# A change to a kernel

A Trainium2 kernel in raw Bass. Each change is traced through the code before it is run; then its result is given, and at the end why.

## The inputs

From the reference program:

~~~python
kernel_name = 'mk_xattn_ffn_d2_seqx_r8_9e6200'
~~~

The reference program's inputs, by name, type and shape:

~~~text
x: float32 [16, 256, 128]
ctx_512: float32 [16, 64, 64]
L0_xattn_Wk: float32 [128, 128]
L0_xattn_bk: float32 [128]
L0_xattn_Wq: float32 [128, 128]
L0_xattn_bq: float32 [128]
L0_xattn_Wv: float32 [128, 128]
L0_xattn_bv: float32 [128]
L0_xattn_Wck: float32 [64, 128]
L0_xattn_bck: float32 [128]
L0_xattn_Wcq: float32 [128, 128]
L0_xattn_bcq: float32 [128]
L0_xattn_Wcv: float32 [64, 128]
L0_xattn_bcv: float32 [128]
L0_xattn_Wp: float32 [128, 128]
L0_xattn_bp: float32 [128]
L0_ffn_w1_w: float32 [512, 128]
L0_ffn_w1_s: float32 [512]
L0_ffn_w2_w: float32 [512, 128]
L0_ffn_w2_s: float32 [512]
L0_ffn_h1_w: float32 [512, 512]
L0_ffn_h1_s: float32 [512]
L0_ffn_h2_w: float32 [512, 512]
L0_ffn_h2_s: float32 [512]
L0_ffn_w3_w: float32 [128, 512]
L0_ffn_w3_s: float32 [128]
L1_xattn_ln1_g: float32 [128]
L1_xattn_ln1_b: float32 [128]
L1_xattn_ln2_g: float32 [128]
L1_xattn_ln2_b: float32 [128]
L1_xattn_a1_wq: float32 [16, 128, 32]
L1_xattn_a1_wk: float32 [16, 128, 32]
L1_xattn_a1_wv: float32 [16, 128, 32]
L1_xattn_a1_li1_w: float32 [512, 128]
L1_xattn_a1_li1_b: float32 [128]
L1_xattn_a1_lnx_g: float32 [128]
L1_xattn_a1_lnx_b: float32 [128]
L1_xattn_a1_lny_g: float32 [128]
L1_xattn_a1_lny_b: float32 [128]
L1_xattn_a1_ln3_g: float32 [128]
L1_xattn_a1_ln3_b: float32 [128]
L1_xattn_a1_li2_w: float32 [128, 512]
L1_xattn_a1_li2_b: float32 [512]
L1_xattn_a1_li3_w: float32 [512, 128]
L1_xattn_a1_li3_b: float32 [128]
L1_xattn_a2_wq: float32 [16, 128, 32]
L1_xattn_a2_wk: float32 [16, 64, 32]
L1_xattn_a2_wv: float32 [16, 64, 32]
L1_xattn_a2_li1_w: float32 [512, 128]
L1_xattn_a2_li1_b: float32 [128]
L1_xattn_a2_lnx_g: float32 [128]
L1_xattn_a2_lnx_b: float32 [128]
L1_xattn_a2_lny_g: float32 [64]
L1_xattn_a2_lny_b: float32 [64]
L1_xattn_a2_ln3_g: float32 [128]
L1_xattn_a2_ln3_b: float32 [128]
L1_xattn_a2_li2_w: float32 [128, 512]
L1_xattn_a2_li2_b: float32 [512]
L1_xattn_a2_li3_w: float32 [512, 128]
L1_xattn_a2_li3_b: float32 [128]
L1_ffn_gate_w: float32 [8, 128]
L1_ffn_gate_b: float32 [8]
L1_ffn_w1: float32 [8, 128, 512]
L1_ffn_b1: float32 [8, 512]
L1_ffn_w2: float32 [8, 512, 128]
L1_ffn_b2: float32 [8, 128]
~~~

## The kernel

This version passes the check below. Parts that the changes do not touch are left out, as marked.

~~~python
from contextlib import ExitStack, contextmanager
import numpy as np
import concourse.bass as bass
from concourse import mybir
from concourse.alu_op_type import AluOpType as ALU
F32 = mybir.dt.float32
F16 = mybir.dt.float16
BF16 = mybir.dt.bfloat16
U32 = mybir.dt.uint32
I32 = mybir.dt.int32
ACT = mybir.ActivationFunctionType
X = mybir.AxisListType.X
P = 128
B, T, C, CC, TC = 16, 256, 128, 64, 64
TILES = B * T // P
H = 16
HID = 512
K4 = HID // P
# ... lines 19 to 22 left out
CAP = 640
CT = CAP // P
HALF = CAP // 2
ROW = C + 1
class Prog:
    def __init__(self, nc, ctx, io):
        self.nc, self.ctx, self.io = nc, ctx, io
        self.turn = 0
    def sb(self, name, shape, dt=F32, ctx=None):
        return (ctx or self.ctx).enter_context(self.nc.sbuf_tensor(name, shape, dt))
    def sem(self, name):
        return self.nc.alloc_semaphore(name)
    def fence(self):
        self.nc.all_engine_barrier()
    @contextmanager
    def phase(self):
        before = self.nc.snapshot_sems()
# ... lines 40 to 53 left out
def constants(pr):
    nc = pr.nc
    pr.ident = pr.sb("ident", [P, P])
    pr.ident16 = pr.sb("ident16", [P, P], F16)
    pr.identb = pr.sb("identb", [P, P], BF16)
    pr.hide_later = pr.sb("hide_later", [P, 4, P], BF16)
    pr.quadrant = pr.sb("quadrant", [P, 4])
    pr.pow_half = pr.sb("pow_half", [P, 8])
    pr.pow_one = pr.sb("pow_one", [P, 8])
    pr.ones = pr.sb("ones", [P, P])
    s = pr.ctx.enter_context(nc.semaphore("const"))
# ... lines 65 to 71 left out
    for m in (pr.ident, pr.ident16, pr.identb):
        nc.gpsimd.affine_select(out=m[:, :], in_=m[:, :], compare_op=ALU.not_equal, fill=1.0, base=0,
                                pattern=[[-1, P]], channel_multiplier=1).then_inc(s, 1)
    nc.gpsimd.affine_select(out=pr.hide_later[:, :, :], in_=pr.hide_later[:, :, :], compare_op=ALU.is_ge,
                            fill=NEG, base=0, pattern=[[0, 4], [-1, P]], channel_multiplier=1).then_inc(s, 1)
    nc.gpsimd.wait_ge(s, 11)
    sq = pr.ctx.enter_context(nc.semaphore("const_q"))
# ... lines 79 to 83 left out
class LayerNorm:
    def __init__(self, pr, name, tiles, mem, twice=False):
        self.nc, self.tiles, self.twice = pr.nc, tiles, twice
        self.stat = pr.sb(name + "_stat", [P, tiles, 6], F32, mem)
        self.mv = pr.sb(name + "_mv", [P, tiles, 2], F32, mem)
        self.tmp = pr.sb(name + "_tmp", [P, 3, tiles], F32, mem)
        self.rstd = pr.sb(name + "_rstd", [P, tiles], F32, mem)
        self.pow_half, self.pow_one = pr.pow_half, pr.pow_one
        self.stats_done, self.aggr_done = pr.sem(name + "_stats"), pr.sem(name + "_aggr")
        self.var_ready, self.rstd_ready = pr.sem(name + "_var"), pr.sem(name + "_rstd")
        self.pow_done = pr.sem(name + "_pow")
    def vector_stats(self, n, src, rows=P):
        v, tiles = self.nc.vector, self.tiles
        mv = self.mv[0:rows]
        for t in range(tiles):
            inst = v.bn_stats(self.stat[0:rows, t, :], src[:, t, :])
        inst.then_inc(self.stats_done, 1)
        v.wait_ge(self.stats_done, n + 1)
        for t in range(tiles):
            inst = v.bn_aggr(mv[:, t, :], self.stat[0:rows, t, :])
        inst.then_inc(self.aggr_done, 1)
        v.wait_ge(self.aggr_done, n + 1)
        v.tensor_scalar(self.tmp[0:rows, 0, :], mv[:, :, 1], EPS, None, ALU.add).then_inc(self.var_ready, 1)
    def gpsimd_rstd(self, n, rows=P):
        g = self.nc.gpsimd
        mv, tmp, r = self.mv[0:rows], self.tmp[0:rows], self.rstd[0:rows, :]
        half, minus = self.pow_half[0:rows, 0:self.tiles], self.pow_one[0:rows, 0:self.tiles]
        g.wait_ge(self.var_ready, n + 1)
        if not self.twice:
            g.tensor_tensor(r, tmp[:, 0, :], half, ALU.pow).then_inc(self.rstd_ready, 1)
            return
        g.tensor_tensor(tmp[:, 1, :], tmp[:, 0, :], minus, ALU.pow)
        g.tensor_tensor(r, tmp[:, 0, :], half, ALU.pow).then_inc(self.pow_done, 1)
        g.wait_ge(self.pow_done, 4 * n + 1)
        g.tensor_tensor(tmp[:, 2, :], mv[:, :, 1], tmp[:, 1, :], ALU.mult).then_inc(self.pow_done, 1)
        g.wait_ge(self.pow_done, 4 * n + 2)
        g.tensor_scalar(tmp[:, 2, :], tmp[:, 2, :], EPS, None, ALU.add).then_inc(self.pow_done, 1)
        g.wait_ge(self.pow_done, 4 * n + 3)
        g.tensor_tensor(tmp[:, 1, :], tmp[:, 2, :], half, ALU.pow).then_inc(self.pow_done, 1)
        g.wait_ge(self.pow_done, 4 * n + 4)
        g.tensor_tensor(r, r, tmp[:, 1, :], ALU.mult).then_inc(self.rstd_ready, 1)
    def vector_normalise(self, n, out, src, rows=P):
        v = self.nc.vector
        v.wait_ge(self.rstd_ready, n + 1)
        for t in range(self.tiles):
            inst = v.tensor_scalar(out[:, t, :], src[:, t, :], self.mv[0:rows, t, 0:1],
                                   self.rstd[0:rows, t:t + 1], ALU.subtract, ALU.mult)
        return inst
class Weights:
    def __init__(self, pr, mem, tag):
        self.pr, self.mem, self.tag, self.tiles, self.loads = pr, mem, tag, {}, []
        self.sem = pr.sem(tag + "_w")
    def add(self, name, shape, *pairs):
        m = self.tiles[name] = self.pr.sb(f"{self.tag}_w_{name}", shape, F32, self.mem)
        self.loads += [(m[...] if part is None else part(m), source) for part, source in pairs]
    def start(self):
        for to, source in self.loads:
            self.pr.load(to, source, self.sem)
    def arrived(self, engine):
        engine.wait_ge(self.sem, 16 * len(self.loads))
    def __getitem__(self, name):
        return self.tiles[name]
class Ring:
    def __init__(self, size):
        self.size, self.uses, self.place, self.drain = size, [], {}, {}
        self.drained = {"a": 0, "v": 0}
    def add(self, use, engine):
        self.place[use] = len(self.uses)
        self.uses.append(use)
        self.drained[engine] += 1
        self.drain[use] = engine, self.drained[engine]
    def slot(self, use):
        return self.place[use] % self.size
    def full(self, use):
        return self.place[use] + 1
# ... lines 159 to 165 stand in the diff
    SCALE = 1.0 / float(np.sqrt(D))
    U, M, NV = 10, 8, 5
    wload = pr.sem("l0a_w")
    Wcat = pr.sb("a_wcat", [P, 4, C], F32, mem)
    bcat = pr.sb("a_bcat", [P, 4, C], F32, mem)
    Wctx = pr.sb("a_wctx", [CC, 2, C], F32, mem)
# ... lines 172 to 174 left out
    for i, x in enumerate("q cq k v".split()):
        pr.load(Wcat[:, i, :], io["L0_xattn_W" + x], wload)
        pr.load(bcat[:, i, :], io["L0_xattn_b" + x].partition_broadcast(P), wload)
    for i, x in enumerate("ck cv".split()):
        pr.load(Wctx[:, i, :], io["L0_xattn_W" + x], wload)
        pr.load(bctx[:, i, :], io["L0_xattn_b" + x].partition_broadcast(P), wload)
        pr.load(bp[:, i, :], io["L0_xattn_bp"].partition_broadcast(P), wload)
    pr.load(Wp[:, :], io["L0_xattn_Wp"], wload)
    z = [pr.sb(f"a_z{i}", [P, 2, C], F32, mem) for i in range(2)]
    zT = [pr.sb(f"a_zT{i}", [P, T], F32, mem) for i in range(2)]
    ctx2 = [pr.sb(f"a_ctx2{i}", [CC, P], F32, mem) for i in range(2)]
    qf = [pr.sb(f"a_qf{i}", [P, 3, C], F32, mem) for i in range(2)]
    kcf = pr.sb("a_kcf", [CC, C], F32, mem)
    tok = pr.sb("a_tok", [P, 2, 3, H, W], F16, mem)
    kctok = pr.sb("a_kctok", [CC, H, W], F16, mem)
    QT = [pr.sb(f"a_QT{i}", [P, 2, G, T], F16, mem) for i in range(3)]
    KT = [pr.sb(f"a_KT{i}", [P, G, T], F16, mem) for i in range(3)]
    KcT = [pr.sb(f"a_KcT{i}", [P, G, TC], F16, mem) for i in range(3)]
    V = [pr.sb(f"a_V{i}", [P, 2, H, W], F32, mem) for i in range(3)]
    Vc = [pr.sb(f"a_Vc{i}", [P, 2, 4, 2, W // 2], F32, mem) for i in range(3)]
    nm = pr.sb("a_nm", [P, 2, 4, 2, G], F16, mem)
    nmT = pr.sb("a_nmT", [W, T], F16, mem)
# ... lines 197 to 205 left out
    cleared = [*(m[...] for m in V + Vc), tok[:, :, :, :, NM:], kctok[:, :, NM:]]
    for i, m in enumerate(cleared):
        (nc.gpsimd if i < 3 else nc.vector).memset(m, 0.0).then_inc(s0, 1)
    nc.vector.wait_ge(s0, len(cleared))
    for i in range(3):
        nc.vector.memset(V[i][:, :, :, D:D + 1], 1.0)
        for a in range(2):
            nc.vector.memset(Vc[i][TC * a:TC * a + TC, :, :, a, D:D + 1], 1.0)
# ... lines 214 to 220 stand in the diff
    z_ready, ctx_ready, high, khigh, low = (pr.sem("a_" + x) for x in ("z", "ctx", "high", "khigh", "low"))
    pro_full, pro_a, pro_v = (pr.sem("a_pro_" + x) for x in ("full", "a", "v"))
    max_full, max_done, nm_placed = pr.sem("a_max_full"), pr.sem("a_max"), pr.sem("a_nm_placed")
# ... lines 224 to 229 left out
    FIRST, LAST = -4, B + 1
    def batches(n, u, slots):
        pairs = [(part, *divmod(U * n + u - slot, U)) for part, slot in slots.items()]
        return [(part, batch) for part, batch, rest in pairs if rest == 0 and 0 <= batch < B]
# ... lines 234 to 243 left out
    maxima = [("late", 1, 0), ("late", 0, 0), ("late", 1, 1), ("late", 0, 1), ("early", 1, 0), ("early", 0, 0),
# ... lines 245 to 247 left out
    def tensor_drained(use):
        engine, count = ring.drain[use]
        if engine == "a":
# ... lines 251 to 253 left out
    def tensor_projection(use):
# ... lines 255 to 258 left out
        if kind == "z":
            nc.tensor.wait_ge(z_ready, n + 1)
            for t in range(2):
                inst = nc.tensor.transpose(bank[:, t * P:t * P + P], z[n % 2][:, t, :], pr.ident[:, :])
        elif kind in ("qk0", "qk1"):
# ... lines 264 to 269 stand in the diff
            nc.tensor.wait_ge(ctx_ready, n + 1)
            inst = nc.tensor.matmul(bank[:, 0:C], ctx2[n % 2][:, :], Wctx[:, kind == "cv", :], start=True, stop=True)
        elif kind == "v":
# ... lines 273 to 275 left out
        elif kind in ("q0", "q1"):
            t = int(kind[1])
            nc.tensor.wait_ge(low, 3 * n + t + 1)
            for a in range(2):
                for g in range(G):
                    to = (a * G + g) * P
                    inst = nc.tensor.transpose(bank.bitcast(F16)[:, to:to + P], tok[:, t, a, 4 * g:4 * g + 4, :].rearrange("p h w -> p (h w)"),
                                               pr.ident16[:, :])
        elif kind == "k":
            for g in range(G):
                for t in range(2):
                    to = (g * 2 + t) * P
                    inst = nc.tensor.transpose(bank.bitcast(F16)[:, to:to + P], tok[:, t, 2, 4 * g:4 * g + 4, :].rearrange("p h w -> p (h w)"),
                                               pr.ident16[:, :])
        elif kind == "kc":
            nc.tensor.wait_ge(low, 3 * n + 3)
# ... lines 292 to 301 left out
        inst.then_inc(pro_full, 1)
# ... lines 303 to 328 left out
    def tensor_scores(n, u):
# ... lines 330 to 344 left out
        else:
            for g in range(G):
                for i in range(2):
                    r, half = rows(2 * (u - 8) + i), slice(TC * (g % 2), TC * (g % 2) + TC)
# ... lines 349 to 415 left out
    def tensor_program():
        for n in range(FIRST, LAST + 1):
            for u in range(U):
                if 0 <= n < B:
# ... lines 420 to 422 left out
                if u in (3, 5, 7, 9) and 0 <= n < B:
                    tensor_values(n, u // 2 - 1)
                if u == 1 and 0 <= n - 1 < B:
                    tensor_values(n - 1, G)
                for use in projections(n, u):
                    tensor_projection(use)
# ... lines 429 to 434 stand in the diff
                nc.vector.wait_ge(pro_full, ring.full(("z", n - 2)))
            ln.vector_normalise(n, z[n % 2], src).then_inc(z_ready, 1)
    def vector_max(n, m):
# ... lines 438 to 440 left out
        if m == 0 and n:
            nc.vector.wait_ge(pro_full, ring.full(("nm", n - 1)))
        if kind == "late":
            out, groups = nm[:, 1, pe, 0, 2 * pair:2 * pair + 2], 2
        elif kind == "early":
# ... lines 446 to 455 left out
    def vector_projection(use):
        kind, n = use
        bank = bank_of(use)
# ... lines 459 to 464 stand in the diff
                                    bcat[:, 0:3, :].rearrange("p a c -> p (a c)"), ALU.add).then_inc(pro_v, 1)
        elif kind == "ck":
            if n:
                nc.vector.wait_ge(low, 3 * n)
            nc.vector.tensor_tensor(kcf[:, :], bank[0:TC, 0:C], bctx[0:TC, 0, :], ALU.add).then_inc(pro_v, 1)
# ... lines 470 to 473 left out
        elif kind == "cv":
            for a in range(2):
                half = slice(TC * a, TC * a + TC)
                heads = lambda m: m[half, :].rearrange("p (j i a d) -> p i a j d", j=4, a=2, d=D)
                for i in range(2):
                    inst = nc.vector.tensor_tensor(Vc[n % 3][half, i, :, a, 0:D], heads(bank[:, 0:C])[:, i, a, :, :],
# ... lines 480 to 506 left out
    def vector_program():
        for n in range(FIRST, LAST + 1):
            for u in range(U):
                for m, batch in batches(n, u, MAXIMA):
                    vector_max(batch, m)
                for use in projections(n, u):
                    if DRAIN[use[0]] == "v":
# ... lines 514 to 519 stand in the diff
        nc.scalar.wait_ge(pro_full, ring.full(use))
        bank16 = bank.bitcast(F16)
        if kind == "z":
            nc.scalar.activation(zT[n % 2][:, :], bank[:, 0:T], ACT.Copy).then_inc(pro_a, 1)
        elif kind in ("q0", "q1"):
            t = int(kind[1])
            nc.scalar.activation(QT[n % 3][:, :, :, t * P:t * P + P].rearrange("p a g t -> p (a g) t"),
                                 bank16[:, :].rearrange("p (a t) -> p a t", t=P), ACT.Copy).then_inc(pro_a, 1)
        elif kind == "k":
            nc.scalar.activation(KT[n % 3][:, :, :].rearrange("p g t -> p (g t)"), bank16[:, :], ACT.Copy).then_inc(pro_a, 1)
        elif kind == "kc":
            nc.scalar.activation(KcT[n % 3][:, :, :].rearrange("p g t -> p (g t)"), bank16[:, 0:G * TC],
                                 ACT.Copy).then_inc(pro_a, 1)
        elif kind == "nm":
            if n:
                nc.scalar.wait_ge(nm_placed, 64 * n)
            nc.scalar.activation(nmT[:, :], bank16[0:W, 0:T], ACT.Copy).then_inc(pro_a, 1)
        else:
            nc.scalar.activation(yT[:, :], bank[:, 0:T], ACT.Copy).then_inc(pro_a, 1)
    def scalar_high(n, t):
# ... lines 540 to 542 left out
        nc.scalar.activation(qtok[:, :, 0:3:2, :], q8.unsqueeze(2).to_broadcast([P, 2 * H, 2, D]),
                             ACT.Copy).then_inc(high, 1)
# ... lines 545 to 555 left out
    def scalar_values(n, use):
        nc.scalar.wait_ge(av_done, NV * n + (2, 4, 5)[use])
        if use == 0 and n >= 2:
            nc.scalar.wait_ge(pro_full, ring.full(("e2", n - 2)))
        nc.scalar.activation(ysT[n % 2][:, use, :], psum[:, 4 + use % 2, :], ACT.Copy).then_inc(ys_ready, 1)
    def scalar_program():
        for n in range(FIRST, LAST + 1):
            for u in range(U):
                if 0 <= n < B:
# ... lines 565 to 568 left out
                    scalar_high(batch, t)
                for use in projections(n, u):
                    if DRAIN[use[0]] == "a":
                        scalar_projection(use)
# ... lines 573 to 578 stand in the diff
        if t < 2:
            nc.gpsimd.wait_ge(pro_v, ring.drain[(f"qk{t}", n)][1])
            ktok = quarters(tok[:, t, 2, :, :].rearrange("p h w -> p (h w)"))
            k8, n_rows = qf[t][:, 2, :].rearrange("p (h d) -> p h d", d=D), P
        else:
            nc.gpsimd.wait_ge(pro_v, ring.drain[("ck", n)][1])
            ktok = quarters(kctok[:, :, :].rearrange("p h w -> p (h w)"))
            k8, n_rows = kcf[:, :].rearrange("p (h d) -> p h d", d=D), TC
        nc.gpsimd.tensor_copy(ktok[:, :, 0:2, :], k8.unsqueeze(2).to_broadcast([n_rows, H, 2, D])).then_inc(khigh, 1)
        if t < 2:
            nc.gpsimd.wait_ge(high, 2 * n + t + 1)
            qtok = quarters(tok[:, t, 0:2, :, :].rearrange("p a h w -> p (a h w)"))
            q8 = qf[t][:, 0:2, :].rearrange("p a (h d) -> p (a h) d", d=D)
            nc.gpsimd.tensor_tensor(qtok[:, :, 1, :], q8, qtok[:, :, 0, :], ALU.subtract)
        nc.gpsimd.wait_ge(khigh, 3 * n + t + 1)
        nc.gpsimd.tensor_tensor(ktok[:, :, 2, :], k8, ktok[:, :, 0, :], ALU.subtract).then_inc(low, 1)
    def gpsimd_select(n, u):
# ... lines 596 to 598 left out
        nc.gpsimd.affine_select(out=diagonal, in_=diagonal, compare_op=ALU.is_ge, fill=0.0, base=0,
                                pattern=[[0, 4], [1, P]], channel_multiplier=-1).then_inc(sel_done, 1)
    def gpsimd_program():
        for n in range(FIRST, LAST + 1):
            for u in range(U):
                if u < 8 and 0 <= n < B:
                    gpsimd_select(n, u)
                for _, batch in batches(n, u, {0: -33}):
                    ln.gpsimd_rstd(batch)
                for _, batch in batches(n, u, {0: -24}):
# ... lines 609 to 614 stand in the diff
            for j in range(4):
                nc.sync.dma_start(QT[n % 3][W * j + NM:W * j + NM + 1, :, :, :],
                                  nmT[8 * j:8 * j + 8, :]).then_inc(nm_placed, 16)
    tensor_program()
    vector_program()
    scalar_program()
# ... lines 621 to 657 stand in the diff
    SLOTS = 16
    CLOSE = spread(5, 0.27, 0.6, SLOTS)
    PRO = spread(1, 0.7, 1.0, SLOTS)
    NORM = spread(2, 0.18, 0.98, SLOTS)
# ... lines 662 to 664 left out
    def tensor_product(n, u):
# ... lines 666 to 678 left out
        if u < 8:
            m = u // 2
            if u == 0:
                nc.tensor.wait_ge(zT_low, n + 1)
# ... lines 683 to 696 left out
    def tensor_prologue(n):
        bank = psum[:, 0, :]
        nc.tensor.wait_ge(z_ready, n + 1)
        if n:
            nc.tensor.wait_ge(zT_low, n)
        for t in range(4):
            inst = nc.tensor.transpose(bank[:, t * P:t * P + P], z[n % 2][:, t, :], pr.ident[:, :])
        inst.then_inc(pro_full, 1)
# ... lines 705 to 713 left out
        to = slice(t * P, t * P + P)
# ... lines 715 to 733 left out
    def vector_gated(n, m):
# ... lines 735 to 739 left out
        nc.vector.scalar_tensor_tensor(whole[m % 2][:, :], bank, w["w2_s"][:, m:m + 1], gate[m % 2][:, :],
                                       ALU.mult, ALU.mult).then_inc(gated, 1)
    def vector_low_first(n, m):
        nc.vector.wait_ge(act_done, 16 * n + 2 * m + 2)
        nc.vector.tensor_tensor(hT[0][1][:, m, :], whole[m % 2][:, :], hT[0][0][:, m, :],
                                ALU.subtract).then_inc(low_done, 1)
    def vector_low(n, u):
        m, out = u % 4, outputs(u, n)
        nc.vector.wait_ge(act_done, 16 * n + u + 1)
        nc.vector.tensor_tensor(out[1][:, m, :], whole[m % 2][:, :], out[0][:, m, :],
                                ALU.subtract).then_inc(low_done, 1)
    def vector_closing(n):
        tokens = pr.x[:, 4 * n:4 * n + 4, :]
        nc.vector.wait_ge(y_full, n + 1)
        if n:
            nc.vector.wait_ge(added, n)
        nc.vector.tensor_tensor(res[:, :, :], psum[:, 5 + n % 2, :].rearrange("p (t c) -> p t c", t=4),
# ... lines 757 to 772 stand in the diff
                        vector_gated(n, slot // 2)
                        if slot > 1:
                            vector_low_first(n, slot // 2 - 1)
# ... lines 776 to 779 left out
                if 0 <= n - 1 and 4 in at(CLOSE, slot):
                    vector_closing(n - 1)
                if 0 <= n + 1 < NB and slot in PRO:
# ... lines 783 to 791 stand in the diff
            nc.scalar.wait_ge(full, 16 * n + u + 1)
            if m >= 2:
                nc.scalar.wait_ge(gated, 4 * n + m)
            nc.scalar.activation(gate[m % 2][:, :], bank, ACT.Silu, scale=w["w1_s"][:, m:m + 1]).then_inc(act_done, 1)
        else:
            nc.scalar.wait_ge(gated, 4 * n + m + 1)
            nc.scalar.activation(hT[0][0][:, m, :], whole[m % 2][:, :], ACT.Copy).then_inc(act_done, 1)
    def scalar_next(n, u):
        m, bank, out = u % 4, psum[:, 1 + u % 4, :], outputs(u, n)
        scale = w[("h1_s", "h2_s")[u // 4 - 2]][:, m:m + 1]
        nc.scalar.wait_ge(full, 16 * n + u + 1)
        nc.scalar.wait_ge(low_done, 12 * n + u - 5)
        nc.scalar.activation(whole[m % 2][:, :], bank, ACT.Gelu, scale=scale)
        nc.scalar.activation(out[0][:, m, :], bank, ACT.Gelu, scale=scale).then_inc(act_done, 1)
    def scalar_program():
        for n in range(-1, NB):
            for slot in range(SLOTS):
                if 0 <= n and slot < 8:
                    scalar_first(n, slot)
                elif 0 <= n:
                    scalar_next(n, slot)
                if n + 1 < NB and slot in PRO:
# ... lines 814 to 820 stand in the diff
    tensor_program()
    vector_program()
    scalar_program()
    gpsimd_program()
    pr.fence()
def fold_weights(pr, mem, tag, weights):
# ... lines 827 to 829 left out
    for n, (w, gain, offset, out, plus) in enumerate(weights):
        nc.vector.tensor_copy(wide[n][0:w.shape[0], :], offset.to_broadcast([w.shape[0], P])).then_inc(copied, 1)
    for n, (w, gain, offset, out, plus) in enumerate(weights):
        bank = psum[:, n, :]
        nc.tensor.wait_ge(copied, n + 1)
        if out.shape[1] == HID:
            inst = nc.tensor.matmul(bank, wide[n][0:w.shape[0], :], w, start=True, stop=True)
        else:
            for m in range(K4):
# ... lines 839 to 841 left out
    for n, (w, gain, offset, out, plus) in enumerate(weights):
# ... lines 843 to 845 left out
        else:
            nc.vector.tensor_tensor(out, psum[:, n, 0:K4], plus, ALU.add).then_inc(done, 1)
# ... lines 848 to 870 left out
def mha_ffn(pr, mem, tag, w, dst, meanwhile):
# ... lines 872 to 880 left out
    ln = LayerNorm(pr, tag + "_ln", 4, mem)
    z_ready, pro_full, zT_ready = (pr.sem(f"{tag}_{x}") for x in ("z", "pro_full", "zT"))
    full, act_done, y_full, y_out, added = (pr.sem(f"{tag}_{x}") for x in ("full", "act", "y_full", "y_out", "added"))
    NB, SLOTS = TILES // 4, 4
# ... lines 885 to 887 left out
    def tensor_program():
        for n in range(-1, NB + 1):
            for slot in range(SLOTS):
# ... lines 891 to 901 left out
                if 0 <= n + 1 < NB and slot in PRO:
                    nc.tensor.wait_ge(z_ready, n + 2)
# ... lines 904 to 907 left out
                    inst.then_inc(pro_full, 1)
    def tensor_closing(n, t):
        bank, to = psum[:, 5 + n % 2, :], slice(t * P, t * P + P)
# ... lines 911 to 919 left out
    def vector_closing(n):
        tokens = dst[:, 4 * n:4 * n + 4, :]
# ... lines 922 to 927 left out
        nc.vector.tensor_tensor(tokens, tokens, res[:, :, :], ALU.add).then_inc(added, 1)
    def vector_normed(n, k):
        tokens = src[:, 4 * n:4 * n + 4, :]
        if k == 0:
            ln.vector_stats(n, tokens)
        else:
            if n >= 2:
                nc.vector.wait_ge(pro_full, n - 1)
            ln.vector_normalise(n, z[n % 2], tokens).then_inc(z_ready, 1)
    def vector_program():
        for n in range(-2, NB + 1):
            for slot in range(SLOTS):
                if 0 <= n - 1 and 4 in at(CLOSE, slot):
                    vector_closing(n - 1)
                if 0 <= n + 1 < NB and slot in PRO:
                    nc.vector.wait_ge(pro_full, n + 2)
# ... lines 944 to 965 left out
def self_attention(pr, mem, tag, w, meanwhile):
    nc, psum = pr.nc, pr.psum
    D, G, U = 32, 4, 8
# ... lines 969 to 976 left out
    V = [pr.sb(f"{tag}_V{i}", [P, 2, HID], F32, mem) for i in range(3)]
# ... lines 978 to 1002 left out
    nc.vector.tensor_copy(wide[:, :], w["by"][:, :].to_broadcast([P, P])).then_inc(folded, 1)
# ... lines 1004 to 1019 left out
    u_done, z_ready = pr.sem(tag + "_u_done"), pr.sem(tag + "_z")
    pro_full, pro_a, pro_v = (pr.sem(f"{tag}_pro_{x}") for x in ("full", "a", "v"))
# ... lines 1022 to 1045 left out
    def tensor_drained(use):
        engine, count = ring.drain[use]
# ... lines 1048 to 1051 left out
    def tensor_projection(use):
# ... lines 1053 to 1055 left out
        if kind == "z":
            nc.tensor.wait_ge(z_ready, n + 1)
            for t in range(2):
                inst = nc.tensor.transpose(bank[:, t * P:t * P + P], z[n % 2][:, t, :], pr.ident[:, :])
            inst.then_inc(pro_full, 1)
        elif kind in "qk":
# ... lines 1062 to 1065 left out
            inst.then_inc(pro_full, 1)
        elif kind == "v":
            nc.tensor.matmul(bank, zT[:, k * P:k * P + P], w["wv"][:, :], start=True, stop=True).then_inc(pro_full, 1)
        elif kind == "nm":
# ... lines 1070 to 1072 left out
            inst.then_inc(pro_full, 1)
        else:
# ... lines 1075 to 1079 left out
            inst.then_inc(pro_full, 1)
# ... lines 1081 to 1164 left out
    def vector_normed(n, k):
        un = two(u_, n)
        if k == 0:
            ln_in.vector_stats(n, two(src, n))
        elif k == 1:
            ln_in.vector_normalise(n, zi, two(src, n)).then_inc(u_done, 1)
            nc.vector.wait_ge(u_done, 3 * n + 1)
            nc.vector.tensor_tensor(zi[:, :, :], zi[:, :, :], row2(w["g"]), ALU.mult).then_inc(u_done, 1)
            nc.vector.wait_ge(u_done, 3 * n + 2)
            nc.vector.tensor_tensor(un, zi[:, :, :], row2(w["b"]), ALU.add).then_inc(u_done, 1)
            nc.vector.wait_ge(u_done, 3 * n + 3)
            ln_x.vector_stats(n, un)
        else:
            if n >= 2:
                nc.vector.wait_ge(pro_full, ring.full(("z", n - 2, 0)))
            ln_x.vector_normalise(n, z[n % 2], un).then_inc(z_ready, 1)
    def vector_max(n, m):
        g, e = divmod(m, 2)
        nc.vector.wait_ge(max_full, U * n + m + 1)
        if m == 0 and n:
            nc.vector.wait_ge(pro_full, ring.full(("nm", n - 1, 0)))
# ... lines 1186 to 1188 left out
    def vector_projection(use):
        kind, n, k = use
        nc.vector.wait_ge(pro_full, ring.full(use))
# ... lines 1192 to 1208 left out
    def vector_scaled(n):
        nc.vector.wait_ge(rb_there, 256 * (n + 1))
        nc.vector.wait_ge(num_out, G * (n + 1))
        if n:
            nc.vector.wait_ge(pro_full, ring.full(("o", n - 1, 0)))
# ... lines 1214 to 1231 left out
    def scalar_projection(use):
        kind, n, k = use
        nc.scalar.wait_ge(pro_full, ring.full(use))
        if kind == "z":
            nc.scalar.activation(zT[:, :], bank[:, 0:T], ACT.Copy).then_inc(pro_a, 1)
# ... lines 1237 to 1242 left out
        else:
            nc.scalar.activation(nmT[n % 2][:, :], bank.bitcast(F16)[:, 0:T], ACT.Copy).then_inc(pro_a, 1)
# ... lines 1245 to 1250 left out
    def scalar_values(n, g):
# ... lines 1252 to 1254 left out
        nc.scalar.activation(num[n % 2][:, g, :], psum[:, 4 + g % 2, 0:T], ACT.Copy).then_inc(num_out, 1)
# ... lines 1256 to 1267 left out
    def gpsimd_select(n, u):
# ... lines 1269 to 1272 left out
        for kb in range(2):
            diagonal = prob[unit % 4][:, :, 3 * P * kb:3 * P * kb + P]
            inst = nc.gpsimd.affine_select(out=late[unit % 4][:, :, kb, :], in_=diagonal, compare_op=ALU.is_gt, fill=0.0,
                                           base=0, pattern=[[0, 2], [-1, P]], channel_multiplier=1)
# ... lines 1277 to 1302 left out
def cross_attention(pr, mem, tag, w, meanwhile):
    nc, psum = pr.nc, pr.psum
    D, G, U = 32, 4, 8
# ... lines 1306 to 1315 left out
    V = [pr.sb(f"{tag}_V{i}", [P, H // 2, 2, D], F32, mem) for i in range(3)]
    nm = pr.sb(tag + "_nm", [P, 2, P], F16, mem)
    nmT = [pr.sb(f"{tag}_nmT{i}", [P, T], F16, mem) for i in range(2)]
# ... lines 1319 to 1325 left out
    group_row = pr.sb(tag + "_group_row", [P, G, TC], F16, mem)
# ... lines 1327 to 1336 left out
    for g in range(G):
        for a in range(2):
            half = group_col[TC * a:TC * a + TC, g, a, :].rearrange("p (k r) -> p k r", r=G)
            nc.vector.memset(half[:, :, g], 1.0)
    nc.vector.tensor_copy(group_row[:, :, :], group[:, :].unsqueeze(2).to_broadcast([P, G, TC])).then_inc(s0, 1)
    nc.vector.wait_ge(s0, 3)
    w.arrived(nc.vector), w.arrived(nc.tensor)
    folded, multiplied = pr.sem(tag + "_folded"), pr.sem(tag + "_multiplied")
    wide = pr.sb(tag + "_offset", [P, G, P], F32, mem)
    for i, (x, offset) in enumerate((("wq", "bx"), ("wk", "by"), ("wv", "by"))):
        for m in range(G):
            inst = nc.tensor.matmul(psum[:, i, m:m + 1], w[x][:, m * P:m * P + P], w[offset][:, :], start=(m == 0),
                                    stop=True, skip_group_check=True)
    inst.then_inc(multiplied, 1)
    nc.vector.wait_ge(multiplied, 1)
    for i, m in enumerate((bq, bk, bv)):
# ... lines 1353 to 1365 left out
    ln_in = LayerNorm(pr, tag + "_lni", 2, mem)
    ln_x = LayerNorm(pr, tag + "_lnx", 2, mem)
    ln_c = LayerNorm(pr, tag + "_lnc", 1, mem)
    u_done, z_ready = pr.sem(tag + "_u_done"), pr.sem(tag + "_z")
    pro_full, pro_a, pro_v = (pr.sem(f"{tag}_pro_{x}") for x in ("full", "a", "v"))
# ... lines 1371 to 1389 left out
    def tensor_drained(use):
        engine, count = ring.drain[use]
# ... lines 1392 to 1395 left out
    def tensor_projection(use):
# ... lines 1397 to 1400 left out
        if kind == "z":
            nc.tensor.wait_ge(z_ready, 2 * (n + 1))
            for t in range(2):
                nc.tensor.transpose(bank[:, t * P:t * P + P], z[n % 2][:, t, :], pr.ident[:, :])
            nc.tensor.transpose(bank[0:CC, T:T + P], zc[n % 2][:, 0, :], pr.ident[:, :]).then_inc(pro_full, 1)
        elif kind in ("q0", "q1"):
# ... lines 1407 to 1411 left out
            inst.then_inc(pro_full, 1)
        elif kind == "k":
# ... lines 1414 to 1416 left out
            inst.then_inc(pro_full, 1)
        elif kind == "v":
            nc.tensor.matmul(bank, cT[:, :], w["wv"][:, :], start=True, stop=True).then_inc(pro_full, 1)
        elif kind == "nm":
# ... lines 1421 to 1423 left out
            inst.then_inc(pro_full, 1)
        else:
# ... lines 1426 to 1430 left out
            inst.then_inc(pro_full, 1)
# ... lines 1432 to 1444 left out
    def tensor_scores(n, e):
        if n or e:
            nc.tensor.wait_ge(exp_done, 2 * n + e)
        for i in range(2):
            for j in range(4):
                q, half = slice(D * j, D * j + D), slice(TC * (j % 2), TC * (j % 2) + TC)
# ... lines 1451 to 1454 left out
        for i in range(2):
            for j in range(4):
                q, half = slice(D * j, D * j + D), slice(TC * (j % 2), TC * (j % 2) + TC)
# ... lines 1458 to 1493 left out
    def vector_normed(n, k):
        un = two(u_, n)
        if k == 0:
            ln_in.vector_stats(n, un)
        elif k == 1:
            ln_in.vector_normalise(n, zi, un).then_inc(u_done, 1)
            nc.vector.wait_ge(u_done, 3 * n + 1)
            nc.vector.tensor_tensor(zi[:, :, :], zi[:, :, :], row2(w["g"]), ALU.mult).then_inc(u_done, 1)
            nc.vector.wait_ge(u_done, 3 * n + 2)
            nc.vector.tensor_tensor(un, zi[:, :, :], row2(w["b"]), ALU.add).then_inc(u_done, 1)
        elif k == 2:
            ln_c.vector_stats(n, pr.ctx2[:, n:n + 1, :])
        elif k == 3:
            nc.vector.wait_ge(u_done, 3 * n + 3)
            ln_x.vector_stats(n, un)
        else:
            if n >= 2:
                nc.vector.wait_ge(pro_full, ring.full(("z", n - 2)))
            ln_x.vector_normalise(n, z[n % 2], un).then_inc(z_ready, 1)
            ln_c.vector_normalise(n, zc[n % 2], pr.ctx2[:, n:n + 1, :]).then_inc(z_ready, 1)
    def vector_max(n, e):
        nc.vector.wait_ge(max_full, 2 * n + e + 1)
        if e == 0 and n:
            nc.vector.wait_ge(pro_full, ring.full(("nm", n - 1)))
# ... lines 1518 to 1522 left out
    def vector_output(n):
        use = ("o", n)
        nc.vector.wait_ge(pro_full, ring.full(use))
# ... lines 1526 to 1536 left out
    def vector_scaled(n):
        nc.vector.wait_ge(rb_there, 64 * (n + 1))
        nc.vector.wait_ge(num_out, 2 * (n + 1))
        if n:
            nc.vector.wait_ge(pro_full, ring.full(("o", n - 1)))
# ... lines 1542 to 1555 left out
    def scalar_projection(use):
        kind, n = use
        bank = bank_of(use)
        nc.scalar.wait_ge(pro_full, ring.full(use))
        if kind == "z":
            nc.scalar.activation(cT[:, :], bank[0:CC, T:T + P], ACT.Copy)
            nc.scalar.activation(zT[:, :], bank[:, 0:T], ACT.Copy).then_inc(pro_a, 1)
# ... lines 1563 to 1572 left out
        elif kind == "v":
            for a in range(2):
                half = slice(TC * a, TC * a + TC)
# ... lines 1576 to 1578 left out
        else:
            nc.scalar.activation(nmT[n % 2][:, :], bank.bitcast(F16)[:, 0:T], ACT.Copy).then_inc(pro_a, 1)
# ... lines 1581 to 1586 left out
    def scalar_values(n, e):
# ... lines 1588 to 1590 left out
        nc.scalar.activation(num[n % 2][:, 2 * e:2 * e + 2, :].rearrange("p g t -> p (g t)"), psum[:, 4, :],
                             ACT.Copy).then_inc(num_out, 1)
# ... lines 1593 to 1609 left out
    def gpsimd_program():
        for n in range(FIRST, LAST + 1):
            for u in range(U):
                for _, batch in batches(n, u, {0: -29}):
                    ln_in.gpsimd_rstd(batch)
                for _, batch in batches(n, u, {0: -27}):
                    ln_c.gpsimd_rstd(batch)
                for _, batch in batches(n, u, {0: -25}):
                    ln_x.gpsimd_rstd(batch)
                for _, batch in batches(n, u, {0: 17}):
                    gpsimd_output(batch)
    def sync_program():
        for n in range(B):
# ... lines 1623 to 1627 left out
    pr.fence()
    meanwhile()
# ... lines 1630 to 1634 left out
    pr.fence()
def expert_rows(pr):
    nc = pr.nc
    pr.tokens_in = nc.dram_tensor("expert_in", [E * CAP + TILES * P, ROW], F32).ap()
# ... lines 1639 to 1655 stand in the diff
def moe(pr, mem, dst):
    nc, io, psum, xn = pr.nc, pr.io, pr.psum, pr.u
    tokens_in, tokens_out = pr.tokens_in, pr.tokens_out
    gates = pr.sem("m_w")
    gate_w = pr.sb("m_gate_w", [P, E], F32, mem)
    gate_b = pr.sb("m_gate_b", [P, E], F32, mem)
    pr.load(gate_w[:, :], io["gate_wT"], gates)
    pr.load(gate_b[:, :], io["L1_ffn_gate_b"].partition_broadcast(P), gates)
    nc.sync.wait_ge(gates, 32)
    w1 = [pr.sb(f"m_w1_{i}", [P, HID], F32, mem) for i in range(2)]
    w2 = [pr.sb(f"m_w2_{i}", [P, K4, C], F32, mem) for i in range(2)]
    b1 = [pr.sb(f"m_b1_{i}", [P, K4], F32, mem) for i in range(2)]
    b2 = [pr.sb(f"m_b2_{i}", [P, C], F32, mem) for i in range(2)]
    xt = [pr.sb(f"m_xt{i}", [P, CT, ROW], F32, mem) for i in range(2)]
    number = [pr.sb(f"m_number{i}", [P, CT], U32, mem) for i in range(2)]
    xT = [pr.sb(f"m_xT{i}", [P, CAP], F32, mem) for i in range(2)]
    hT = [pr.sb(f"m_hT{i}", [P, K4, CAP], F32, mem) for i in range(2)]
    ys = pr.sb("m_ys", [P, CT, C], F32, mem)
    def one(name, n):
        return io["L1_ffn_" + name][n:n + 1, :, :].rearrange("e p f -> (e p) f")
# ... lines 1676 to 1687 left out
    before = [pr.sb(f"m_before{i}", [P, 4, E], F32, mem) for i in range(2)]
# ... lines 1689 to 1694 left out
    nc.gpsimd.iota(iota_i[:, :, :], [[0, 4], [1, E]], base=0, channel_multiplier=0).then_inc(sg, 1)
    nc.gpsimd.iota(token_i[:, :], [[P, TILES]], base=0, channel_multiplier=1).then_inc(sg, 1)
    nc.gpsimd.affine_select(out=tri[:, :], in_=pr.ones[:, :], compare_op=ALU.is_ge, fill=0.0, base=0,
                            pattern=[[1, P]], channel_multiplier=-1).then_inc(sg, 1)
# ... lines 1699 to 1705 left out
    nc.gpsimd.wait_ge(pr.cleared, 16 * 2 * E)
    ln = LayerNorm(pr, "m_ln", 4, mem)
    z_ready, logits_ready, copied, there = (pr.sem("m_" + x) for x in ("z", "logits", "copied", "there"))
    zT_full, zT_out, scored = pr.sem("m_zT_full"), pr.sem("m_zT_out"), pr.sem("m_scored")
    route_v, place_full, chance_ready = pr.sem("m_route_v"), pr.sem("m_place"), pr.sem("m_chance")
    NB = TILES // 4
# ... lines 1712 to 1715 left out
    def tensor_score(n, k):
        if k == 0:
            nc.tensor.wait_ge(z_ready, n + 1)
# ... lines 1719 to 1745 left out
    def vector_normed(n, k):
        tokens = pr.x[:, 4 * n:4 * n + 4, :]
        if k == 0:
            ln.vector_stats(n, tokens)
        else:
            if n >= 2:
                nc.vector.wait_ge(copied, n - 1)
                nc.vector.wait_ge(zT_full, n - 1)
            ln.vector_normalise(n, z[n % 2], tokens).then_inc(z_ready, 1)
# ... lines 1755 to 1758 left out
    def vector_route_first(n):
# ... lines 1760 to 1766 left out
        v.tensor_tensor(d[:, :, :], logits[p][:, :, :], wide(tmp), ALU.subtract).then_inc(route_v, 1)
# ... lines 1768 to 1770 left out
        v.tensor_tensor(pick[:, :, :], iota_e[:, :, :], pick[:, :, :], ALU.subtract).then_inc(route_v, 1)
# ... lines 1772 to 1779 left out
    def vector_route_second(n):
# ... lines 1781 to 1797 left out
        v.tensor_tensor(tmp[:, :], tmp[:, :], four(own_row, n), ALU.subtract).then_inc(route_v, 1)
# ... lines 1799 to 1823 left out
    def scalar_score(n):
# ... lines 1825 to 1827 left out
        nc.scalar.activation(zT[:, :], psum[:, 0, :], ACT.Copy).then_inc(zT_out, 1)
    def scalar_routing():
        scalar_score(0)
        for n in range(NB):
# ... lines 1832 to 1838 left out
            nc.scalar.activation(send[p][:, :, 0:C], z[p][:, :, :], ACT.Copy).then_inc(copied, 1)
# ... lines 1840 to 1851 left out
    def sync_routing():
# ... lines 1853 to 1858 left out
        nc.sync.wait_ge(there, 64 * NB)
# ... lines 1860 to 1871 left out
    def sync_second(n):
# ... lines 1873 to 1878 left out
        nc.sync.dma_start(b2[p][:, :], one("b2", n).partition_broadcast(P).rearrange("q e c -> q (e c)")).then_inc(second_in, 16)
# ... lines 1880 to 1902 left out
        for half in range(2):
# ... lines 1904 to 1975 left out
    pr.fence()
# ... lines 1977 to 1995 left out
    nc.sync.wait_ge(written, 16 * 4)
    pr.fence()
def program(nc, io, out, per):
# ... lines 1999 to 2022 stand in the diff
            pr.xo = pr.sb("xo_sb", [P, TILES, C], F32, b_outer)
            bf = mha_ffn_weights(pr, b_outer, "bf", "a1")
            with pr.phase() as mem:
# ... lines 2026 to 2038 left out
def by_chunk(v):
    return np.ascontiguousarray(v.reshape(-1, P, *v.shape[1:]).swapaxes(0, 1))
def ffn_layout(k, v):
    if k.endswith("_w"):
        v = by_chunk(v.T)
        return np.ascontiguousarray(v[:, 0]) if v.shape[1] == 1 else v
# ... lines 2045 to 2065 left out
def kernel(**inputs):
# ... lines 2067 to 2070 left out
    for _ in range(2):
        nc = bacc.Bacc("TRN2", target_bir_lowering=False, num_devices=1)
        io = {k: nc.dram_tensor(f"in_{k}_dram", v.shape, mybir.dt.from_np(v.dtype), kind="ExternalInput").ap()
# ... lines 2074 to 2078 left out
~~~

## The check

Each version is built for the chip and then run in the instruction-level simulator with its race detector on. The run must end, and the outputs must be finite and agree with the reference within bounds. A version can fail by a data race, a semaphore race, a deadlock, NaN or inf, wrong values, a read of memory that it has not written, or a refusal by the build. The simulator fills memory that was never written with NaN and refuses most reads of bytes that still belong to an earlier tile.

## Change 1, to the kernel above

~~~diff
--- before.py
+++ after.py
@@ -159,7 +159,7 @@
     def before(self, use):
         k = self.place[use] - self.size
         return self.uses[k] if k >= 0 else None
-def l0_attention(pr, mem, meanwhile):
+def l0_attention(pr, mem, ffn, meanwhile):
     nc, io, psum = pr.nc, pr.io, pr.psum
     D, G, W = 8, 4, 32
     NM = 3 * D
@@ -214,7 +214,6 @@
     nc.vector.memset(tok[:, :, 2, :, NM:NM + 1], 1.0)
     nc.vector.memset(kctok[:, :, NM:NM + 1], 1.0).then_inc(s0, 1)
     nc.vector.wait_ge(s0, len(cleared) + 1)
-    nc.sync.wait_ge(wload, 16 * 15)
     pr.fence()
     meanwhile()
     ln = LayerNorm(pr, "aln", 2, mem)
@@ -264,6 +263,7 @@
             t = int(kind[2])
             if t == 0:
                 tensor_drained(("z", n))
+                nc.tensor.wait_ge(wload, 16 * 15)
             inst = nc.tensor.matmul(bank[:, 0:3 * C], zT[n % 2][:, t * P:t * P + P],
                                     Wcat[:, 0:3, :].rearrange("p a c -> p (a c)"), start=True, stop=True)
         elif kind in ("ck", "cv"):
@@ -429,6 +429,7 @@
     def vector_normed(n, k):
         src = pr.x[:, 2 * n:2 * n + 2, :]
         if k == 0:
+            nc.vector.wait_ge(pr.x_in[n // 2], 16)
             ln.vector_stats(n, src)
         else:
             if n >= 2:
@@ -459,6 +460,7 @@
         nc.vector.wait_ge(pro_full, ring.full(use))
         if kind in ("qk0", "qk1"):
             t = int(kind[2])
+            nc.vector.wait_ge(wload, 16 * 15)
             if n:
                 nc.vector.wait_ge(low, 3 * (n - 1) + t + 1)
             nc.vector.tensor_tensor(qf[t][:, :, :].rearrange("p a c -> p (a c)"), bank[:, 0:3 * C],
@@ -514,6 +516,10 @@
                         vector_projection(use)
                 for k, batch in batches(n, u, {0: -33, 1: -29}):
                     vector_normed(batch, k)
+                if n == B - 1 and u in (2, 5):
+                    ffn.vector_normed(0, u // 5)
+                if n == B and u in (2, 5):
+                    ffn.vector_normed(1, u // 5)
     def scalar_projection(use):
         kind, n = use
         bank = bank_of(use)
@@ -573,6 +579,7 @@
     def gpsimd_context(n):
         if n >= 2:
             nc.gpsimd.wait_ge(pro_full, ring.full(("cv", n - 2)))
+        nc.gpsimd.wait_ge(pr.ctx_in, 16)
         nc.gpsimd.tensor_copy(ctx2[n % 2][:, :].rearrange("c (a t) -> c a t", a=2),
                               pr.ctxT[:, n:n + 1, :].to_broadcast([CC, 2, TC])).then_inc(ctx_ready, 1)
     def gpsimd_stack(n, t):
@@ -609,6 +616,10 @@
                     gpsimd_context(batch)
                 for t, batch in batches(n, u, {0: -21, 1: -18, 2: -17}):
                     gpsimd_stack(batch, t)
+                if u == 5 and 1 <= n <= len(ffn.pieces):
+                    ffn.gpsimd_split(n - 1)
+                if n >= B - 1 and u == 3 and n <= B:
+                    ffn.ln.gpsimd_rstd(n - B + 1)
     def sync_program():
         for n in range(B):
             nc.sync.wait_ge(pro_a, ring.drain[("nm", n)][1])
@@ -621,37 +632,54 @@
     gpsimd_program()
     sync_program()
     pr.fence()
-def l0_ffn_weights(pr, mem):
-    w = Weights(pr, mem, "f")
-    for name, shape in (("w1_w", [P, HID]), ("w2_w", [P, HID]), ("h1_w", [P, K4, HID]), ("h2_w", [P, K4, HID]),
-                        ("w3_w", [P, K4, C]), ("w1_s", [P, K4]), ("w2_s", [P, K4]), ("h1_s", [P, K4]),
-                        ("h2_s", [P, K4])):
-        w.add(name, shape, (None, pr.io["L0_ffn_" + name]))
-    w.add("w3_s", [P, C], (None, pr.io["L0_ffn_w3_s"].partition_broadcast(P)))
-    return w
-def l0_ffn(pr, mem, w, meanwhile):
+class FirstFfn:
+    def __init__(self, pr, mem):
+        self.nc, self.x = pr.nc, pr.x
+        w = self.w = Weights(pr, mem, "f")
+        for name, shape in (("w1_w", [P, HID]), ("w2_w", [P, HID]), ("h1_w", [P, K4, HID]), ("h2_w", [P, K4, HID]),
+                            ("w3_w", [P, K4, C]), ("w1_s", [P, K4]), ("w2_s", [P, K4]), ("h1_s", [P, K4]),
+                            ("h2_s", [P, K4])):
+            w.add(name, shape, (None, pr.io["L0_ffn_" + name]))
+        w.add("w3_s", [P, C], (None, pr.io["L0_ffn_w3_s"].partition_broadcast(P)))
+        self.start = w.start
+        self.names = ("w1_w", "w2_w", "h1_w", "h2_w", "w3_w")
+        self.parts = {x: [pr.sb(f"f_{x}{half}", list(w[x].shape), F16, mem) for half in "hl"] for x in self.names}
+        self.z = [pr.sb(f"f_z{i}", [P, 4, C], F32, mem) for i in range(2)]
+        self.ln = LayerNorm(pr, "f_ln", 4, mem)
+        self.high, self.low, self.z_ready, self.pro_full = (
+            pr.sem("f_" + x) for x in ("high", "low", "z", "pro_full"))
+        self.pieces = [("w1_w", None), ("w2_w", None), *(("h1_w", k) for k in range(K4)),
+                       *(("h2_w", k) for k in range(K4)), ("w3_w", None)]
+    def gpsimd_split(self, i):
+        g, (name, k) = self.nc.gpsimd, self.pieces[i]
+        if i == 0:
+            self.w.arrived(g)
+        whole, high, low = (m[...] if k is None else m[:, k, :] for m in (self.w[name], *self.parts[name]))
+        g.tensor_copy(high, whole).then_inc(self.high, 1)
+        g.wait_ge(self.high, i + 1)
+        g.tensor_tensor(low, whole, high, ALU.subtract).then_inc(self.low, 1)
+    def vector_normed(self, n, k):
+        tokens = self.x[:, 4 * n:4 * n + 4, :]
+        if k == 0:
+            self.ln.vector_stats(n, tokens)
+        else:
+            if n >= 2:
+                self.nc.vector.wait_ge(self.pro_full, n - 1)
+            self.ln.vector_normalise(n, self.z[n % 2], tokens).then_inc(self.z_ready, 1)
+def l0_ffn(pr, mem, early, meanwhile):
     nc, psum = pr.nc, pr.psum
+    w, parts, z, ln, z_ready, pro_full = early.w, early.parts, early.z, early.ln, early.z_ready, early.pro_full
     w.arrived(nc.scalar), w.arrived(nc.vector)
-    high, low = pr.sem("f_high"), pr.sem("f_low")
-    parts = {}
-    for i, name in enumerate(("w1_w", "w2_w", "h1_w", "h2_w", "w3_w")):
-        m = w[name]
-        parts[name] = [pr.sb(f"f_{name}{x}", list(m.shape), F16, mem) for x in "hl"]
-        nc.scalar.activation(parts[name][0][...], m[...], ACT.Copy).then_inc(high, 1)
-        nc.vector.wait_ge(high, i + 1)
-        nc.vector.tensor_tensor(parts[name][1][...], m[...], parts[name][0][...], ALU.subtract).then_inc(low, 1)
-    nc.tensor.wait_ge(low, len(parts))
+    nc.tensor.wait_ge(early.low, len(early.pieces))
     def pair(name, shape):
         return [pr.sb(f"f_{name}{x}", shape, F16, mem) for x in "hl"]
-    z = [pr.sb(f"f_z{i}", [P, 4, C], F32, mem) for i in range(2)]
     zT = [pair(f"zT{i}", [P, N4]) for i in range(2)]
     gate = [pr.sb(f"f_gate{i}", [P, N4], F32, mem) for i in range(2)]
     whole = [pr.sb(f"f_whole{i}", [P, N4], F32, mem) for i in range(2)]
     hT = [pair(f"hT{i}", [P, K4, N4]) for i in range(2)]
     hlast = [pair(f"hlast{i}", [P, K4, N4]) for i in range(2)]
     res = pr.sb("f_res", [P, 4, C], F32, mem)
-    ln = LayerNorm(pr, "f_ln", 4, mem)
-    z_ready, pro_full, zT_high, zT_low = (pr.sem("f_" + x) for x in ("z", "pro_full", "zT_high", "zT_low"))
+    zT_high, zT_low = pr.sem("f_zT_high"), pr.sem("f_zT_low")
     full, act_done, gated, low_done = (pr.sem("f_" + x) for x in ("full", "act", "gated", "lows"))
     y_full, y_out, added = (pr.sem("f_" + x) for x in ("y_full", "y_out", "added"))
     NB = TILES // 4
@@ -757,16 +785,8 @@
                                 w["w3_s"][:, :].unsqueeze(1).to_broadcast([P, 4, C]), ALU.mult).then_inc(y_out, 1)
         nc.vector.wait_ge(y_out, n + 1)
         nc.vector.tensor_tensor(tokens, tokens, res[:, :, :], ALU.add).then_inc(added, 1)
-    def vector_normed(n, k):
-        tokens = pr.x[:, 4 * n:4 * n + 4, :]
-        if k == 0:
-            ln.vector_stats(n, tokens)
-        else:
-            if n >= 2:
-                nc.vector.wait_ge(pro_full, n - 1)
-            ln.vector_normalise(n, z[n % 2], tokens).then_inc(z_ready, 1)
     def vector_program():
-        for n in range(-2, NB + 1):
+        for n in range(-1, NB + 1):
             for slot in range(SLOTS):
                 if 0 <= n < NB:
                     if slot < 8 and slot % 2:
@@ -783,9 +803,9 @@
                     nc.vector.wait_ge(zT_high, n + 2)
                     nc.vector.tensor_tensor(zT[(n + 1) % 2][1][:, :], psum[:, 0, :], zT[(n + 1) % 2][0][:, :],
                                             ALU.subtract).then_inc(zT_low, 1)
-                if 0 <= n + 2 < NB:
+                if 2 <= n + 2 < NB:
                     for k in at(NORM, slot):
-                        vector_normed(n + 2, k)
+                        early.vector_normed(n + 2, k)
     def scalar_first(n, u):
         m, bank = u // 2, psum[:, 1 + u % 4, :]
         if u % 2 == 0:
@@ -814,7 +834,7 @@
                     nc.scalar.wait_ge(pro_full, n + 2)
                     nc.scalar.activation(zT[(n + 1) % 2][0][:, :], psum[:, 0, :], ACT.Copy).then_inc(zT_high, 1)
     def gpsimd_program():
-        for n in range(NB):
+        for n in range(2, NB):
             ln.gpsimd_rstd(n)
     pr.fence()
     meanwhile()
@@ -1639,17 +1659,16 @@
     pr.tokens_out = nc.dram_tensor("expert_out", [TILES * P + CAP, C], F32).ap()
     pr.empty = pr.sb("empty", [P, CT, ROW])
     spare = pr.sb("spare", [P, CT], I32)
-    made, s = pr.sem("empty_made"), pr.sem("empty_v")
-    pr.cleared = pr.sem("cleared")
-    nc.gpsimd.iota(spare[:, :], [[P, CT]], base=TILES * P, channel_multiplier=1).then_inc(made, 1)
-    nc.vector.memset(pr.empty[:, :, :], 0.0).then_inc(s, 1)
-    nc.vector.wait_ge(made, 1)
-    nc.vector.wait_ge(s, 1)
-    nc.vector.tensor_copy(pr.empty[:, :, C], spare[:, :]).then_inc(made, 1)
-    nc.sync.wait_ge(made, 2)
+    pr.spare, pr.empty_made, pr.cleared = spare, pr.sem("empty_made"), pr.sem("cleared")
 def by_tile(rows, first, tiles=CT):
     return rows[first:first + tiles * P, :].rearrange("(t p) c -> p t c", p=P)
 def clear_rows(pr):
+    g, made = pr.nc.gpsimd, pr.empty_made
+    g.iota(pr.spare[:, :], [[P, CT]], base=TILES * P, channel_multiplier=1).then_inc(made, 1)
+    g.memset(pr.empty[:, :, :], 0.0).then_inc(made, 1)
+    g.wait_ge(made, 2)
+    g.tensor_copy(pr.empty[:, :, C], pr.spare[:, :]).then_inc(made, 1)
+    pr.nc.sync.wait_ge(made, 3)
     for e in range(E):
         pr.nc.sync.dma_start(by_tile(pr.tokens_in, e * CAP), pr.empty[:, :, :]).then_inc(pr.cleared, 16)
         pr.nc.sync.dma_start(by_tile(pr.tokens_out, e * N4, 4), pr.empty[:, 0:4, 0:C]).then_inc(pr.cleared, 16)
@@ -1999,24 +2018,29 @@
     with ExitStack() as ctx:
         pr = Prog(nc, ctx, io)
         pr.psum = ctx.enter_context(nc.psum_tensor("psum", [P, 8, 512], F32))
+        pr.x = pr.sb("x_sb", [P, TILES, C])
+        pr.ctxT = pr.sb("ctxT", [CC, B, TC])
+        pr.ctx2 = pr.sb("ctx2", [P, B, CC])
+        pr.x_in, pr.ctx_in = [pr.sem(f"x_in{i}") for i in range(8)], pr.sem("ctx_in")
+        x_tiles = io["x"].rearrange("b (t p) c -> p (b t) c", p=P)
+        def x_piece(engine, i):
+            engine.dma_start(pr.x[:, 4 * i:4 * i + 4, :], x_tiles[:, 4 * i:4 * i + 4, :]).then_inc(pr.x_in[i], 16)
+        def others(f):
+            for i in range(1, 8):
+                x_piece((nc.sync, nc.scalar)[i % 2], i)
+            f.start()
+            for a in range(2):
+                nc.scalar.dma_start(pr.ctx2[TC * a:TC * a + TC, :, :], io["ctx"]).then_inc(pr.ctx_in, 16)
+        x_piece(nc.sync, 0)
+        nc.scalar.dma_start(pr.ctxT[:, :, :], io["ctxT"]).then_inc(pr.ctx_in, 16)
         constants(pr)
-        pr.x = pr.sb("x_sb", [P, TILES, C])
         expert_rows(pr)
-        io_in = ctx.enter_context(nc.semaphore("io_in"))
-        nc.sync.dma_start(pr.x[:, :, :], io["x"].rearrange("b (t p) c -> p (b t) c", p=P)).then_inc(io_in, 16)
-        pr.ctxT = pr.sb("ctxT", [CC, B, TC])
-        nc.scalar.dma_start(pr.ctxT[:, :, :], io["ctxT"]).then_inc(io_in, 16)
-        pr.ctx2 = pr.sb("ctx2", [P, B, CC])
-        for a in range(2):
-            nc.scalar.dma_start(pr.ctx2[TC * a:TC * a + TC, :, :], io["ctx"]).then_inc(io_in, 16)
-        nc.sync.wait_ge(io_in, 64)
-        pr.fence()
         with pr.phase() as b_outer:
             b = mha_weights(pr, b_outer, "b", "a1", "ln1")
             with pr.phase() as f_outer:
-                f = l0_ffn_weights(pr, f_outer)
+                f = FirstFfn(pr, f_outer)
                 with pr.phase() as mem:
-                    l0_attention(pr, mem, f.start)
+                    l0_attention(pr, mem, f, lambda: others(f))
                 with pr.phase() as mem:
                     l0_ffn(pr, mem, f, lambda: (b.start(), clear_rows(pr)))
             pr.u = pr.sb("u_sb", [P, TILES, C], F32, b_outer)
~~~

### Trace

1. The hunks in order.
 - `l0_attention` takes `ffn`; the sync wait on `wload` before the fence goes.
 - The `wload` wait returns on tensor at qk0 and on vector at qk0/qk1.
 - `vector_normed` waits `pr.x_in[n // 2]`.
 - The vector loop calls `ffn.vector_normed` at n = 15 and 16.
 - `gpsimd_context` waits `pr.ctx_in` for 16.
 - The gpsimd loop gains `gpsimd_split` and `ffn.ln.gpsimd_rstd`.
 - `FirstFfn` holds weights, fp16 parts, z, the LayerNorm and semaphores; `l0_ffn` uses them and skips the LayerNorm of blocks 0 and 1.
 - `clear_rows` fills `empty` on gpsimd.
 - `program` issues x in eight pieces, ctxT early and ctx2 inside `others`; the wait `io_in` 64 and a fence go.

2. `wload`. Fifteen loads: 8 for Wcat/bcat, 2*3 for Wctx/bctx/bp, 1 for Wp. 16 * 15 = 240 is the whole total, so only the completion of all of them meets the wait. Could ck or cv on tensor read `Wctx` before qk0 has waited? The projection order is in left-out lines. The gpsimd slots put stack t=0 (needs qk0) at -21 and t=2 (needs ck) at -17, which suggests qk0 first; nothing printed contradicts it.

3. `x_in`. Batch n reads tiles 2n and 2n+1; piece i holds tiles 4i to 4i+3. Batch 0 uses piece 0, batch 7 tiles 14 and 15 in piece 3, batch 15 tiles 30 and 31 in piece 7. Each piece has its own semaphore with one DMA of 16, so each wait has one meaning. Closed by `pr.x_in[n // 2], 16`.

4. Early FFN norm. With B = 16, at n = 15, u = 2 gives k = 0 and u = 5 gives k = 1; gpsimd at n = 15, u = 3 does rstd(0), at n = 16 rstd(1). Vector waits `rstd_ready` 1, then 2. Can stats(1) overwrite `tmp` before rstd(0) has read it? Vector has already waited `rstd_ready` 1 in normalise(0). The tokens of blocks 0 and 1 are batches 0 to 3, finished many iterations earlier; the residual code is left out.

5. `gpsimd_split`. Pieces are 1+1+4+4+1 = 11; n runs 1 to 11, i from 0 to 10. `high` reaches i+1 before the subtract, and tensor waits `early.low` for 11. Weights arrive through `self.w.arrived(g)` at i = 0; their loads are started by `f.start()` in `others`, ahead of the loop. No cycle: the loads depend on nothing in the loop. In `l0_ffn`, vector's first block to normalise is now 2 (`2 <= n + 2`), at n = 0, and gpsimd starts at 2; z_ready counts 1, 2, then 3. These counts join up.

6. Space. During attention the fp16 parts add 2+2+8+8+2 = 22 KiB and z 4 KiB per partition. The attention total cannot be formed since tiles are left out; the printed tiles are far below 208 KiB.

7. `clear_rows`. iota and memset both increment `made`; gpsimd waits 2, the copy makes 3, sync waits 3. All on one new semaphore, each wait requiring all increments so far. GpSimd writes SBUF only, which it may.

8. `ctx_in`. The writers are:
`nc.scalar.dma_start(pr.ctxT[:, :, :], io["ctxT"]).then_inc(pr.ctx_in, 16)`
and, in `others`, twice
`nc.scalar.dma_start(pr.ctx2[...], io["ctx"]).then_inc(pr.ctx_in, 16)`.
The total is 48. The only wait is `nc.gpsimd.wait_ge(pr.ctx_in, 16)`. Does 16 mean that ctxT has landed? `others` runs as `meanwhile()` right after `pr.fence()`. The barrier holds engines, and no engine has waited for the ctxT DMA, so nothing printed requires its completion before the ctx2 DMAs are issued. Three DMAs may then be in flight on one semaphore. The Trainium skill's DMA page says a DMA's 16 is a sum of separate per-engine increments, that completion is not FIFO per issuing engine, and that two DMAs in flight sharing a semaphore can pass a wait early. So 8 from ctxT and 8 from ctx2, or a whole ctx2, can meet the wait, and gpsimd copies `pr.ctxT` unguarded. The scalar queue does not keep their increments of `ctx_in` apart.

9. Does another line order ctxT before the read? The removed `nc.sync.wait_ge(io_in, 64)` and its fence did so. The `wload` waits concern other DMAs. `constants` and `expert_rows` wait on no ctx semaphore. The suspicion stands, with the first wait reached in `gpsimd_context(0)`, near the start of the attention loop.

10. ctx2 as well. It is read in `cross_attention` by `ln_c.vector_stats(n, pr.ctx2[:, n:n + 1, :])`. `ctx_in` is a new name, and the diff adds no wait for 48; unchanged lines cannot name it. Nothing printed waits on `ctx_in` for 48 before that vector read. Lines 40 to 53 of `phase` are left out.

11. Weighing. Loop counts, the split, the x pieces and the empty rows hold. The shared `ctx_in` is the fault met first: a wait for 16 that three unordered DMAs can satisfy, at the start of the attention. The likeliest report is a semaphore race on `ctx_in`, raised by the detector even if ctxT in practice lands first.

Verdict before the run: it fails with a semaphore race (chance of passing: 10 in 100).

### Result

The version failed with a semaphore race.

~~~text
SemaphoreRace: Activation (I-143) increments semaphore 108:ctx_in from 16 to 32 and is not ordered after Pool (I-6576)'s wait for it >= 16, which can be met by Activation (I-50) (incremented it to 16) and also by this update: on hardware the wait may pass after either.
~~~

## Why change 1 failed

Another version passed the same check. Against the failing version:

~~~diff
--- before.py
+++ after.py
@@ -579,7 +579,7 @@
     def gpsimd_context(n):
         if n >= 2:
             nc.gpsimd.wait_ge(pro_full, ring.full(("cv", n - 2)))
-        nc.gpsimd.wait_ge(pr.ctx_in, 16)
+        nc.gpsimd.wait_ge(pr.ctxT_in, 16)
         nc.gpsimd.tensor_copy(ctx2[n % 2][:, :].rearrange("c (a t) -> c a t", a=2),
                               pr.ctxT[:, n:n + 1, :].to_broadcast([CC, 2, TC])).then_inc(ctx_ready, 1)
     def gpsimd_stack(n, t):
@@ -1361,6 +1361,7 @@
     nc.vector.tensor_copy(group_row[:, :, :], group[:, :].unsqueeze(2).to_broadcast([P, G, TC])).then_inc(s0, 1)
     nc.vector.wait_ge(s0, 3)
     w.arrived(nc.vector), w.arrived(nc.tensor)
+    nc.vector.wait_ge(pr.ctx2_in, 32)
     folded, multiplied = pr.sem(tag + "_folded"), pr.sem(tag + "_multiplied")
     wide = pr.sb(tag + "_offset", [P, G, P], F32, mem)
     for i, (x, offset) in enumerate((("wq", "bx"), ("wk", "by"), ("wv", "by"))):
@@ -2021,7 +2022,8 @@
         pr.x = pr.sb("x_sb", [P, TILES, C])
         pr.ctxT = pr.sb("ctxT", [CC, B, TC])
         pr.ctx2 = pr.sb("ctx2", [P, B, CC])
-        pr.x_in, pr.ctx_in = [pr.sem(f"x_in{i}") for i in range(8)], pr.sem("ctx_in")
+        pr.x_in = [pr.sem(f"x_in{i}") for i in range(8)]
+        pr.ctxT_in, pr.ctx2_in = pr.sem("ctxT_in"), pr.sem("ctx2_in")
         x_tiles = io["x"].rearrange("b (t p) c -> p (b t) c", p=P)
         def x_piece(engine, i):
             engine.dma_start(pr.x[:, 4 * i:4 * i + 4, :], x_tiles[:, 4 * i:4 * i + 4, :]).then_inc(pr.x_in[i], 16)
@@ -2030,9 +2032,9 @@
                 x_piece((nc.sync, nc.scalar)[i % 2], i)
             f.start()
             for a in range(2):
-                nc.scalar.dma_start(pr.ctx2[TC * a:TC * a + TC, :, :], io["ctx"]).then_inc(pr.ctx_in, 16)
+                nc.scalar.dma_start(pr.ctx2[TC * a:TC * a + TC, :, :], io["ctx"]).then_inc(pr.ctx2_in, 16)
         x_piece(nc.sync, 0)
-        nc.scalar.dma_start(pr.ctxT[:, :, :], io["ctxT"]).then_inc(pr.ctx_in, 16)
+        nc.scalar.dma_start(pr.ctxT[:, :, :], io["ctxT"]).then_inc(pr.ctxT_in, 16)
         constants(pr)
         expert_rows(pr)
         with pr.phase() as b_outer:
~~~

Three DMAs on the scalar queue increment one semaphore: ctxT by `nc.scalar.dma_start(pr.ctxT[:, :, :], io["ctxT"]).then_inc(pr.ctx_in, 16)` and, inside `others`, two ctx2 halves with `.then_inc(pr.ctx_in, 16)`. The total is 48, but the only wait is `nc.gpsimd.wait_ge(pr.ctx_in, 16)`. `others` runs as `meanwhile()` after the fence, and no engine waits for ctxT's completion before the ctx2 DMAs are issued. So the Activation update from 16 to 32 (I-143, likely a ctx2 half) is not ordered after Pool's wait (I-6576), which I-50 (likely ctxT) or that update can meet. That is the rule the message states.

The failing version dropped `nc.sync.wait_ge(io_in, 64)` and the fence after it, which demanded the full count from all four input DMAs.

The repair gives ctxT its own `ctxT_in`, whose 16 only that DMA supplies, and ctx2 its own `ctx2_in`, with `nc.vector.wait_ge(pr.ctx2_in, 32)` in `cross_attention`, the full sum of two. That is a cure: each wait now demands every increment of its semaphore.

On a chip the result could be wrong: the Trainium skill's page on DMA says completion is not FIFO per issuing engine and that two in-flight DMAs sharing a semaphore can satisfy a wait early, so gpsimd could copy part of `pr.ctxT` before it lands (not run).

The trace in hindsight. The forecast was right. Step 8 decided it: total 48, one wait for 16, three DMAs possibly in flight; the message gives the same wait and the 16 to 32 update.

One detail is false: step 7 calls the semaphore of `clear_rows` new, but the version before already had `pr.sem("empty_made")`. Its counts hold.

Step 2 leaned on left-out projection order ("suggests qk0 first"), and steps 4 and 6 on left-out residual and tile lines. The passing version keeps all those places, so its pass settles them for the check. The ctx2 read of step 10 was not reported; the passing version gives it the wait for 32.

To carry over. When a blanket wait on several input DMAs is split into narrower waits, check that each semaphore's wait counts every increment on it that is ordered neither after the wait nor after the increments that the wait counts, and that every buffer the old wait covered still has a wait before its first read.
